# A change to a kernel

A Trainium2 kernel in raw Bass. Each change is traced through the code before it is run; then its result is given, and at the end why.

## The inputs

The reference program's inputs, by name, type and shape:

~~~text
x: float32 [4, 1024, 256]
ctx_1024: float32 [4, 77, 256]
L0_xattn_Wq: float32 [256, 256]
L0_xattn_bq: float32 [256]
L0_xattn_Wk: float32 [256, 256]
L0_xattn_bk: float32 [256]
L0_xattn_Wv: float32 [256, 256]
L0_xattn_bv: float32 [256]
L0_xattn_Wo: float32 [256, 256]
L0_xattn_bo: float32 [256]
L0_ffn_Wg: float32 [256, 8]
L0_ffn_W1: float32 [8, 256, 1024]
L0_ffn_b1: float32 [8, 1024]
L0_ffn_W2: float32 [8, 1024, 256]
L0_ffn_b2: float32 [8, 256]
~~~

## The kernel

This version passes the check below. Parts that the changes do not touch are left out, as marked.

~~~python
from contextlib import ExitStack
import concourse.bass as bass
from concourse import mybir
from concourse.alu_op_type import AluOpType as ALU
F32 = mybir.dt.float32
F32R = mybir.dt.float32r
BF16 = mybir.dt.bfloat16
I32 = mybir.dt.int32
U32 = mybir.dt.uint32
ACT = mybir.ActivationFunctionType
AX_X = mybir.AxisListType.X
P = 128
B, L, D = 4, 1024, 256
S, H = 77, 16
HD = D // H
SCALE = HD ** -0.5
EPS = 1e-5
E, HID, TOPK = 8, 1024, 2
NTOK = B * L
CAP = -(-NTOK * TOPK * 105 // (E * 100))
CH = 512
NCH = NTOK // CH
SUB = CH // P
KC = D // P
GH = 4
NG = H // GH
GROWS = GH * S
TL = [104, 102, 102]
TO = [0, 104, 206]
TW = max(TL)
NT = NG * len(TL)
TT = 120
XC = 3 * TT
NX = -(-CAP // XC)
ROW = D + 1 + E
BIG = 100000.0
KROWS = 3 * 2 * HD + H
T_Q, T_NEGMAX = 1, 8
T_MAX = (3, 3, 4, 4, 5, 6, 7, 7)
T_SPREAD, T_WO, T_X2T, T_LOGITS, T_EX, T_POS = 2, 3, 8, 9, 10, 11
def segments():
    out = []
    for hl in range(GH):
        for j in range(len(TL)):
            lo, hi = max(hl * S, TO[j]), min((hl + 1) * S, TO[j] + TL[j])
            if lo < hi:
                out.append((hl, j, lo - TO[j], lo - hl * S, hi - lo))
    return out
C_ID = 0
C_TRI = C_ID + P
C_SEL = C_TRI + P
C_BLK = C_SEL + 2 * P
C_ON = C_BLK + 8 * S
C_OH = C_ON + 3 * P
C_IO = C_OH + NT * TW
C_EB = C_IO + TOPK * SUB * E
C_START = C_EB + SUB * E
C_N = C_START + E
def constants(np):
# ... lines 60 to 73 left out
    c[:, C_IO:C_IO + TOPK * SUB * E] = np.tile(np.arange(E), TOPK * SUB)
    c[:, C_EB:C_EB + SUB * E] = np.tile(np.arange(E) * CAP + CAP, SUB)
# ... lines 76 to 78 left out
COUNTS = """xn_stats xn_mv xn_ve xn_rs xn_ready xt_psum xt_ready q_psum q_hi q_lo max_psum max_read negmax
    nmt_psum nmt_ready sc_psum p_ready pv_tile ou_ready dt_ready rd_ready rb_psum ot_ready wo_psum
    xr_bias x1_ready x1_stored x2_stats x2_mv x2_ve x2_rs x2_ready tok_ready x2t_psum x2t_ready lg_psum
    top_ready idx_ready idf_ready dif_ready ex_ready den_ready gate0 gate1 oh_ready gw_ready gate_row
    bothb_ready chosen carry_ready carryb_ready pos_psum over place pk_ready destf_ready dest_ready
    tok_row x_loaded xr_loaded kbm_loaded k_loaded0 k_loaded1 v_loaded0 v_loaded1 pool_set""".split()
EXPERT_COUNTS = """w_high w_split b1_loaded xt_psum xt_high xt_low h_psum h_high h_full h_low l2_done
    y_psum b2g_ready y_ready""".split()
def prime(eng, semaphores):
    for one in semaphores:
        eng.sem_inc(one, 1)
def after(count, primed=1):
    return (max(count, 0) if isinstance(count, int) else count) + primed
def scatter(pool, whole, slots, u, c):
    i, r = c // TOPK, c % TOPK
    pool.indirect_dma_start(
        slots[:, :], bass.IndirectOffsetOnAxis(ap=whole["dest"][:].bitcast(U32)[:, u, r, i:i + 1], axis=0),
        whole["row"][:, u, i, :], None, bounds_check=E * CAP - 1, oob_is_err=False).then_inc(whole["s_scat"][u], 16)
def build(nc, x, ctxT, watt, wg, bcols, brows, w1, b1, w2, b2, cst, out):
    slots = nc.dram_tensor("slots", (E * CAP, ROW), F32, kind="Internal").ap()
    with ExitStack() as top:
        sb = lambda name, shape, dt: top.enter_context(nc.sbuf_tensor(name, shape, dt))
        sem = lambda name: top.enter_context(nc.semaphore(name))
        whole = dict(
            cc=sb("cc", [P, C_N], F32), row=sb("row", [P, 2, SUB, ROW], F32), dest=sb("dest", [P, 2, TOPK, SUB], I32),
            w1raw=sb("w1raw", [P, KC, HID], F32), w2raw=sb("w2raw", [P, HID // P, D], F32), s_init=sem("s_init"), s_scat=[sem(f"s_scat{u}") for u in range(2)],
            s={n: sem("s_" + n) for n in COUNTS}, q_stacked=[sem(f"s_q_stacked{u}") for u in range(2)],
            e={n: sem("e_" + n) for n in EXPERT_COUNTS}, s_w=sem("e_weights"),
            x_in=[sem(f"e_x_in{i}") for i in range(NX)], added=[sem(f"e_added{i}") for i in range(NX)])
        passed = {n: sem("passed_" + n) for n in ("act", "dve", "pool")}
        banks = [top.enter_context(nc.psum_tensor(f"bank{i}", [P, 512], F32)) for i in range(8)]
        with ExitStack() as att:
            attention_and_routing(nc, att, whole, passed, banks, slots, x, ctxT, watt, wg, bcols, brows, w1, w2, cst, out)
        with ExitStack() as ffn:
            experts(nc, ffn, whole, passed, banks, slots, w1, b1, w2, b2, out)
def attention_and_routing(nc, ctx, whole, passed, banks, slots, x, ctxT, watt, wg, bcols, brows, w1, w2, cst, out):
    sb = lambda name, shape, dt: ctx.enter_context(nc.sbuf_tensor(name, shape, dt))
    sem = lambda name: ctx.enter_context(nc.semaphore(name))
    cc, s_init, s_scat = whole["cc"], whole["s_init"], whole["s_scat"]
    s, q_stacked = whole["s"], whole["q_stacked"]
    ident = cc[:, C_ID:C_ID + P]
    wq = sb("wq", [P, KC, D], F32)
# ... lines 121 to 126 left out
    kst = sb("kst", [KROWS, NT, TW], F32R)
    vst = sb("vst", [TW, NT, P], F32)
    vf = sb("vf", [S, B, D], F32)
    fill = sb("fill", [P, ROW], F32)
    k_tiles = nc.dram_tensor("k_tiles", (B, P, NT, TW), F32, kind="Internal").ap()
    k_diag = nc.dram_tensor("k_diag", (B, P, 2 * 8 * S), F32, kind="Internal").ap()
    kbm = sb("kbm", [P, 2, 8 * S], F32R)
# ... lines 134 to 151 left out
    NP = 4
    pr = sb("pr", [TW, NP, CH], F32)
    ou = sb("ou", [P, 2, CH], F32)
    dt = sb("dt", [P, CH], F32)
    row, dest = whole["row"], whole["dest"]
    top8 = sb("top8", [P, SUB, 8], F32)
    idx8 = sb("idx8", [P, SUB, 8], U32)
    idf = sb("idf", [P, TOPK, SUB], F32)
# ... lines 160 to 164 left out
    gw = sb("gw", [P, TOPK, SUB, E], F32)
# ... lines 166 to 173 left out
    tok = sb("tok", [P, SUB], I32)
    with ExitStack() as pre:
        psb = lambda name, shape, dt: pre.enter_context(nc.sbuf_tensor(name, shape, dt))
# ... lines 177 to 181 left out
        kl = psb("kl", [P, 2, B * S], F32R)
        kbh = psb("kbh", [P, B, 2, 8 * S], F32R)
        kbl = psb("kbl", [P, B, 2, 8 * S], F32R)
    c_names = """tables ctx wk ident cst wq rest small k v kf kh kl vf fill kbh kbl hot ones_set k_first k_first_low v_first
        diag kept kept_low""".split()
    cs = {n: sem("c_" + n) for n in c_names}
    with ExitStack() as start:
        block = start.enter_context(nc.Block())
        counts = [*s.values(), *q_stacked, *whole["e"].values(), whole["s_w"], *whole["x_in"]]
        @block.sync
        def _(sp):
            sp.dma_start(cx[:], ctxT).then_inc(cs["ctx"], 16)
            sp.dma_start(cc[:, 0:P], cst[:, 0:P]).then_inc(cs["ident"], 16)
        @block.scalar
        def _(act):
            act.dma_start(wkv[:], watt[:, 0:2]).then_inc(cs["wk"], 16)
            act.dma_start(bc[:], bcols).then_inc(cs["wk"], 16)
            act.dma_start(bv_row[:], brows[0:1, :].to_broadcast([P, D])).then_inc(cs["wk"], 16)
            prime(act, counts[4::5])
            act.wait_ge(cs["fill"], 2)
            act.activation(ex[:], half[:], ACT.Exp).then_inc(cs["tables"], 1)
        @block.tensor
        def _(pe):
            prime(pe, counts[0::5] + counts[1::5])
        @block.vector
        def _(dve):
            prime(dve, counts[2::5] + counts[3::5])
        @block.gpsimd
        def _(pool):
            pool.memset(fill[:], 0.0).then_inc(cs["fill"], 1)
            pool.memset(half[:], -0.5).then_inc(cs["fill"], 1)
            pool.wait_ge(cs["fill"], 2)
            pool.memset(fill[:].bitcast(I32)[:, D:D + 1], int(BIG)).then_inc(cs["fill"], 1)
    xr = sb("xr", [P, SUB, D], F32)
    rd = sb("rd", [P, CH], F32)
    ot = sb("ot", [P, 2, CH], F32)
    x1 = sb("x1", [P, SUB, D], F32)
    x2t = sb("x2t", [P, KC, CH], F32)
    QS = 16 * 19
    xv = x.rearrange("(c i p) d -> c p i d", i=SUB, p=P)
    ov = out.rearrange("(c i p) d -> c p i d", i=SUB, p=P)
    SC, PV = banks[4:6], banks[6:8]
    SLOT_ROWS = E * CAP // P
    FILLS = 6
    assert SLOT_ROWS * P * TOPK >= 0
    def steps(eng, step):
        for k in (-2, -1, 0):
            step(eng, k, k % 2, k // 2, True, k >= -1, k >= 0, False)
        with eng.Fori(0, NCH // 2 - 2) as b:
            step(eng, 2 * b + 1, 1, b, True, True, True, True)
            step(eng, 2 * b + 2, 0, b + 1, True, True, True, True)
        for k in range(NCH - 3, NCH + 1):
            step(eng, k, k % 2, k // 2, k < NCH - 2, k < NCH - 1, k < NCH, True)
    def bcast(ap, shape):
        return ap.to_broadcast(shape)
    with ExitStack() as main:
        block = main.enter_context(nc.Block())
        blk = cc[:, C_BLK:C_BLK + 616].rearrange("p (h s) -> p h s", h=8)
        def diagonal(eng, dst, src, b, m, ready):
            eng.tensor_tensor(dst[:, b, m, :].rearrange("p (h s) -> p h s", h=8),
                              src[:, m, b * S:b * S + S].rearrange("p (a s) -> p a s", a=1).to_broadcast([P, 8, S]),
                              blk, ALU.mult).then_inc(ready, 1)
        def first_keys(eng, r, part, loaded):
            for m in range(2):
                for t in range(3):
                    p0, lo = 64 * m + HD * t, GROWS * m + TO[t]
                    eng.dma_start(kst[r:r + 32, 3 * m + t:NT:6, 0:TL[t]].bitcast(F32),
                                  part[p0:p0 + 32, 0, :, lo:lo + TL[t]].bitcast(F32)).then_inc(loaded, 16)
        def keep_keys(eng, r, part, kept):
            for m in range(2):
                for t in range(3):
                    p0, lo = 64 * m + HD * t, GROWS * m + TO[t]
                    for half_ in range(2):
                        eng.dma_start(k_tiles[1:B, r:r + 32, 3 * m + t + 6 * half_, 0:TL[t]].rearrange("b r c -> r b c"),
                                      part[p0:p0 + 32, 1:B, half_, lo:lo + TL[t]].bitcast(F32)).then_inc(kept, 16)
        def values(eng, n, half_, loaded):
            t0, g0 = 6 * half_, 2 * half_
            for hl, t, p0, s0, rows in segments():
                src = vf[s0:s0 + rows, bass.ds(n, 1), 64 * g0:64 * g0 + 128].rearrange("p a (g w) -> p (a g) w", g=2)
                eng.dma_start(vst[p0:p0 + rows, t0 + t:t0 + 6:3, HD * hl:HD * hl + HD],
                              src[:, :, HD * hl:HD * hl + HD]).then_inc(loaded, 16)
        def sync_context(sp):
            sp.dma_start(wq[:], watt[:, 2]).then_inc(cs["wq"], 16)
            sp.dma_start(cc[:, P:C_N], cst[:, P:C_N]).then_inc(cs["cst"], 16)
            for dst, src in ((wo[:], watt[:, 3]), (wgs[:], wg), (bo_row[:], brows[1:2, :].to_broadcast([P, D]))):
                sp.dma_start(dst, src).then_inc(cs["rest"], 16)
            sp.wait_ge(cs["kbh"], 2)
            sp.dma_start(kbm[:].bitcast(F32), kbh[:, 0].bitcast(F32)).then_inc(s["kbm_loaded"], 16)
            for r in (0, 64):
                first_keys(sp, r, kbh, cs["k_first"])
        def pe_context(pe):
            pe.wait_ge(cs["ctx"], 16)
            pe.wait_ge(cs["wk"], 48)
            for m in range(2):
                for kc in range(KC):
                    mm = pe.matmul(banks[m][:, 0:B * S], wkv[:, 0, kc, P * m:P * m + P], cx[:, kc, :],
                                   start=(kc == 0), stop=(kc == KC - 1))
                mm.then_inc(cs["k"], 1)
        def pe_context_values(pe):
            for b in range(B):
                for kc in range(KC):
                    mm = pe.matmul(banks[4 + b][0:S, 0:D], cx[:, kc, b * S:b * S + S], wkv[:, 1, kc, :],
                                   start=(kc == 0), stop=(kc == KC - 1))
                mm.then_inc(cs["v"], 1)
        def act_context(act):
            act.wait_ge(cs["cst"], 16)
            act.activation(kst[96:112, :, :], cc[96:112, C_OH:C_OH + NT * TW].rearrange("p (t w) -> p t w", t=NT),
                           ACT.Copy).then_inc(cs["hot"], 1)
            for g in range(NG):
                act.activation(vst[:, 3 * g:3 * g + 3, :],
                               cc[0:TW, C_ON:C_ON + 3 * P].rearrange("p (j w) -> p j w", j=3), ACT.Copy)\
                   .then_inc(cs["ones_set"], 1)
            act.activation(tri[:], cc[:, C_TRI:C_TRI + P], ACT.Copy).then_inc(cs["small"], 1)
        def dve_context(dve):
# ... lines 296 to 301 left out
                dve.tensor_tensor(kl[:, m, :], kf[:, m, :], kh[:, m, :], ALU.subtract).then_inc(cs["kl"], 1)
# ... lines 303 to 305 left out
            for b in range(B):
                dve.wait_ge(cs["v"], b + 1)
                dve.tensor_tensor(vf[:, b, :], banks[4 + b][0:S, 0:D], bv_row[0:S, :], ALU.add).then_inc(cs["vf"], 1)
        def dve_context_rest(dve):
            for b in range(1, B):
                for m in range(2):
                    diagonal(dve, kbh, kh, b, m, cs["kbh"])
            dve.memset(ones[:], 1.0).then_inc(cs["small"], 1)
            dve.tensor_copy(carry[:], cc[:, C_START:C_START + E]).then_inc(s["carry_ready"], 1)
            dve.wait_ge(s["carry_ready"], after(1))
            dve.tensor_copy(carryb[:], carry[:]).then_inc(s["carryb_ready"], 1)
        def pool_context(pool):
            pool.wait_ge(cs["fill"], 3)
            done = E * CAP // P * P
            for i, (lo, hi) in enumerate(((done, done + 1), (done + 1, E * CAP))):
                pool.dma_start(slots[lo:hi, :], fill[0:hi - lo, :]).then_inc(s_scat[i], 16)
            pool.wait_ge(cs["cst"], 16)
            pool.wait_ge(cs["kl"], 2)
            for m in range(2):
                diagonal(pool, kbl, kl, 0, m, cs["kbl"])
            pool.wait_ge(cs["kbl"], 2)
            first_keys(pool, 32, kbl, cs["k_first_low"])
            pool.wait_ge(cs["vf"], B)
            pool.wait_ge(cs["ones_set"], NG)
            values(pool, 0, 0, cs["v_first"])
            pool.iota(tok[:], pattern=[[P, SUB]], base=0, channel_multiplier=1).then_inc(s["tok_ready"], 1)
            pool.memset(row[:, 1], 0.0).then_inc(s["pool_set"], 1)
            pool.memset(dest[:, 1], int(BIG)).then_inc(s["pool_set"], 1)
        def sync_step(sp, k, u, n, ln_on, a_on, b_on, f_on):
            a, j, v = k + 1, k - 1, 1 - u
            if f_on:
                sp.wait_ge(s["x1_ready"], after(SUB * j))
                sp.dma_start(xr[:], xv[j]).then_inc(s["xr_loaded"], 16)
            if ln_on:
                sp.wait_ge(s["xn_ready"], after(SUB * (a + 1)))
                sp.dma_start(xt[:], xv[a + 1]).then_inc(s["x_loaded"], 16)
            if ln_on and not a_on:
                sync_context(sp)
            if a_on and b_on and u == 1:
                sp.wait_ge(cs["diag"], 16)
                sp.wait_ge(s["max_psum"], after(SUB * NG * a))
                sp.dma_start(kbm[:].bitcast(F32).rearrange("p m c -> p (m c)"), k_diag[n + 1])\
                  .then_inc(s["kbm_loaded"], 16)
            if b_on and f_on and u == 0:
                stationary(sp, k, n, 1)
            if a_on:
                sp.wait_ge(s["q_lo"], after(2 * (a + 1)))
                sp.wait_ge(s["sc_psum"], after(NT * k))
                for m in range(2):
                    for t in range(3):
                        p0, place_ = 64 * m + HD * t, 2 * (3 * m + t)
                        for r, src in ((0, qh), (32, qh), (64, ql)):
                            sp.dma_start(qs[r:r + 32, v, place_:place_ + 2, :].bitcast(F32),
                                         src[p0:p0 + 32].bitcast(F32)).then_inc(q_stacked[v], 16)
            if f_on:
                sp.wait_ge(s["x1_ready"], after(SUB * (j + 1)))
                sp.dma_start(ov[j], x1[:]).then_inc(s["x1_stored"], 16)
            if a_on:
                sp.wait_ge(s["nmt_ready"], after(a + 1))
                sp.dma_start(qs[96:112, v, :, :].bitcast(F32),
                             bcast(nmt[:].bitcast(F32).rearrange("h (a c) -> h a c", a=1), [H, NT, CH])).then_inc(q_stacked[v], 16)
            if a_on and u == 1:
                if b_on:
                    stationary(sp, a, n + 1, 0)
                else:
                    sp.wait_ge(cs["vf"], B)
                    sp.wait_ge(cs["ones_set"], NG)
                    values(sp, 0, 1, s["v_loaded1"])
                    sp.wait_ge(cs["kbh"], 2 * B)
                    sp.dma_start(k_diag[1:B].rearrange("b p c -> p b c"),
                                 kbh[:, 1:B].bitcast(F32).rearrange("p b m c -> p b (m c)")).then_inc(cs["diag"], 16)
                    for r in (0, 64):
                        keep_keys(sp, r, kbh, cs["kept"])
            if a_on and not f_on:
                for part in range(FILLS * (k + 1) // 2, FILLS * (k + 2) // 2):
                    lo, hi = SLOT_ROWS * part // FILLS, SLOT_ROWS * (part + 1) // FILLS
                    sp.dma_start(slots[lo * P:hi * P, :].rearrange("(n p) r -> p n r", p=P),
                                 bcast(fill[:].rearrange("p (a r) -> p a r", a=1), [P, hi - lo, ROW])).then_inc(s_init, 16)
        def stationary(sp, c, n, half):
            t0 = 6 * half
            sp.wait_ge(cs["kept"], 16 * 24)
            sp.wait_ge(cs["kept_low"], 16 * 12)
            sp.wait_ge(s["sc_psum"], after(NT * (c - 1) + t0 + 6))
            for t in range(3):
                sp.dma_start(kst[0:96, t0 + t:t0 + 6:3, 0:TL[t]].bitcast(F32),
                             k_tiles[n, 0:96, t0 + t:t0 + 6:3, 0:TL[t]]).then_inc(s[f"k_loaded{half}"], 16)
            sp.wait_ge(s["pv_tile"], after(NT * (c - 1) + t0 + 6))
            values(sp, n, half, s[f"v_loaded{half}"])
        @block.sync
        def _(sp):
            steps(sp, sync_step)
            sp.dma_start(whole["w1raw"][:], w1[0]).then_inc(whole["s_w"], 16)
            sp.dma_start(whole["w2raw"][:], w2[0]).then_inc(whole["s_w"], 16)
            sp.wait_ge(s["x1_stored"], after(16 * NCH))
# ... lines 400 to 412 left out
        def pe_values(pe, k, n, t, first):
            g, w = t // 3, TL[t % 3]
            if t % 3 == 0:
                pe.wait_ge(s["ou_ready"], after(NG * k + g - 1))
            if first and t == 0:
                pe.wait_ge(cs["v_first"], 16 * 6)
            if t in (0, 6):
                pe.wait_ge(s[f"v_loaded{t // 6}"], after(16 * 6 * (n + t // 6)))
            pe.wait_ge(s["p_ready"], after(NT * k + t + 1))
            pe.matmul(PV[g % 2][:], vst[0:w, t, :], pr[0:w, t % NP, :], start=(t % 3 == 0), stop=(t % 3 == 2))\
              .then_inc(s["pv_tile"], 1)
        def pe_maxima(pe, a, ba, pair):
            for c in (2 * pair, 2 * pair + 1):
                i, g = c // NG, c % NG
                if c == 0:
                    pe.wait_ge(s["kbm_loaded"], after(16 * (ba + 1)))
                if c < 2:
                    pe.wait_ge(s["q_lo"], after(2 * (a + 1)))
                else:
                    pe.wait_ge(s["max_read"], after(SUB * NG * a + c - 1))
                pe.matmul(banks[2 + c % 2][:, 0:GROWS], qh[:, g // 2, P * i:P * i + P],
                          kbm[:, g // 2, GROWS * (g % 2):GROWS * (g % 2) + GROWS],
                          start=True, stop=True).then_inc(s["max_psum"], 1)
# ... lines 436 to 516 left out
        def _(pe):
            pe_context(pe)
            steps(pe, pe_step)
        def act_group(act, k, g):
            act.wait_ge(s["pv_tile"], after(NT * k + 3 * g + 3))
            act.wait_ge(s["rd_ready"], after(k))
            act.activation(dt[32 * g:32 * g + 32, :], PV[g % 2][64:96, :], ACT.Copy).then_inc(s["dt_ready"], 1)
            act.wait_ge(s["ot_ready"], after(2 * k))
            act.activation(ou[64 * (g % 2):64 * (g % 2) + 64, g // 2, :], PV[g % 2][0:64, :], ACT.Copy)\
               .then_inc(s["ou_ready"], 1)
# ... lines 527 to 565 left out
        def _(act):
            steps(act, act_step)
        def statistics(dve, src, c, stats, name, tiles):
            for i in tiles:
                if name == "x2":
                    dve.wait_ge(s["x1_ready"], after(SUB * c + i + 1))
                dve.wait_ge(s[name + "_mv"], after(SUB * c))
                dve.bn_stats(stats[:, i, :], src[:, i, :]).then_inc(s[name + "_stats"], 1)
        def aggregate(dve, c, stats, moments, name):
            dve.wait_ge(s[name + "_ready"], after(SUB * c))
            dve.wait_ge(s[name + "_stats"], after(SUB * (c + 1)))
            dve.sem_inc(passed["dve"], 1)
            for i in range(SUB):
                dve.bn_aggr(moments[:, i, :], stats[:, i, :]).then_inc(s[name + "_mv"], 1)
        def maxima(dve, a, pair):
            for c in (2 * pair, 2 * pair + 1):
                i, g = c // NG, c % NG
                dve.wait_ge(s["max_psum"], after(SUB * NG * a + c + 1))
                dve.tensor_reduce(mx[:, i, GH * g:GH * g + GH],
                                  banks[2 + c % 2][:, 0:GROWS].rearrange("p (h s) -> p h s", h=GH),
                                  AX_X, ALU.max).then_inc(s["max_read"], 1)
        def dve_step(dve, k, u, n, ln_on, a_on, b_on, f_on):
# ... lines 588 to 624 left out
            if a_on:
# ... lines 626 to 628 left out
                dve.wait_ge(s["nmt_psum"], after(a))
                dve.tensor_scalar(nm[:], mx[:], -1.0, None, ALU.mult).then_inc(s["negmax"], 1)
            if f_on:
                dve.wait_ge(s["x2_rs"], after(j + 1))
                dve.wait_ge(s_scat[v], after(16 * SUB * TOPK * n, 16))
                for i in range(SUB):
                    dve.tensor_scalar(row[:, v, i, 0:D], x1[:, i, :], mv2[:, i, 0:1], rs2[:, i:i + 1],
                                      ALU.subtract, ALU.mult).then_inc(s["x2_ready"], 1)
                dve.wait_ge(s["tok_ready"], after(j + 1))
                dve.tensor_copy(row[:].bitcast(I32)[:, v, :, D], tok[:]).then_inc(s["tok_row"], 1)
            if ln_on:
                dve.wait_ge(s["x_loaded"], after(16 * (a + 2)))
                statistics(dve, xt, a + 1, st, "xn", range(SUB))
                aggregate(dve, a + 1, st, mv, "xn")
            if f_on:
                dve.wait_ge(s["tok_row"], after(j + 1))
                dve.tensor_scalar(tok[:], tok[:], CH, None, ALU.add).then_inc(s["tok_ready"], 1)
                choose(dve, j)
            if ln_on:
# ... lines 648 to 687 left out
        def route(dve, j, v):
# ... lines 689 to 711 left out
            dve.tensor_tensor(over[:], ranks, cc[:, C_EB:C_EB + 32].rearrange("p (i e) -> p i e", e=E),
                              ALU.is_ge).then_inc(s["over"], 1)
            dve.wait_ge(s["gw_ready"], after(j + 1))
            dve.tensor_tensor(row[:, v, :, D + 1:ROW], gw[:, 0], gw[:, 1], ALU.add).then_inc(s["gate_row"], 1)
            dve.wait_ge(s["over"], after(j + 1))
            dve.wait_ge(s["pk_ready"], after(j))
            dve.scalar_tensor_tensor(out=place[:], in0=over[:], scalar=BIG, in1=ranks, op0=ALU.mult, op1=ALU.add)\
# ... lines 719 to 731 left out
        def _(dve):
            steps(dve, dve_step)
        def pool_step(pool, k, u, n, ln_on, a_on, b_on, f_on):
            a, j = k + 1, k - 1
            if f_on:
                pool.wait_ge(s["xr_loaded"], after(16 * (j + 1)))
                pool.tensor_tensor(xr[:], xr[:], bcast(bo_row[:].rearrange("p (a d) -> p a d", a=1), [P, SUB, D]),
                                   ALU.add).then_inc(s["xr_bias"], 1)
                pool.wait_ge(s_init, 16 * FILLS)
                pool.wait_ge(s["pool_set"], after(2))
                pool.wait_ge(s["tok_row"], after(j))
                pool.wait_ge(s["gate_row"], after(j))
                pool.wait_ge(s["dest_ready"], after(j))
                pool.sem_inc(passed["pool"], 1)
                for c in range(SUB * TOPK):
                    scatter(pool, whole, slots, u, c)
                variance_root(pool, j, mv2, ve2, rs2, "x2")
            if ln_on:
                variance_root(pool, a + 1, mv, ve, rs, "xn")
                if not a_on:
                    pool_context(pool)
                elif not b_on:
                    for b in range(1, B):
                        for m in range(2):
                            diagonal(pool, kbl, kl, b, m, cs["kbl"])
                    pool.wait_ge(cs["kbl"], 2 * B)
                    keep_keys(pool, 32, kbl, cs["kept_low"])
        def variance_root(pool, c, moments, plus, root, name):
            pool.wait_ge(s[name + "_rs"], after(c))
            pool.wait_ge(s[name + "_mv"], after(SUB * (c + 1)))
            pool.sem_inc(passed["pool"], 1)
            pool.tensor_scalar(plus[:], moments[:, :, 1], EPS, None, ALU.add).then_inc(s[name + "_ve"], 1)
            pool.wait_ge(s[name + "_ve"], after(c + 1))
            pool.wait_ge(s[name + "_ready"], after(SUB * c))
            pool.tensor_tensor(root[:], plus[:], half[:], ALU.pow).then_inc(s[name + "_rs"], 1)
        @block.gpsimd
        def _(pool):
            steps(pool, pool_step)
def experts(nc, ctx, whole, passed, banks, slots, w1, b1, w2, b2, out):
    sb = lambda name, shape, dt: ctx.enter_context(nc.sbuf_tensor(name, shape, dt))
    ident = whole["cc"][:, C_ID:C_ID + P]
    w1raw, w2raw = whole["w1raw"], whole["w2raw"]
    MT = HID // P
    sizes = [[min(TT, CAP - XC * c - TT * t) for t in range(3)] for c in range(NX)]
    STEPS = NX * MT
# ... lines 777 to 780 left out
    w2l = [sb(f"w2l{i}", [P, MT, D], F32R) for i in range(2)]
    b1s = sb("b1s", [P, E, MT], F32)
    b2r = sb("b2r", [TT, E, D], F32)
    xin = [sb(f"xin{i}", [TT, 3, ROW], F32) for i in range(NX)]
    xh = sb("xh", [P, 2, KC, XC], F32R)
    xl = sb("xl", [P, 2, KC, XC], F32R)
    NH = 4
# ... lines 788 to 790 left out
    b2g = sb("b2g", [TT, 2, 3, D], F32)
    ys = sb("ys", [TT, 2, 3, D], F32)
    XT, HB, YB = banks[0:2], [banks[2], banks[3], banks[7]], banks[4:7]
    s, x_in, added, s_w = whole["e"], whole["x_in"], whole["added"], whole["s_w"]
    block = ctx.enter_context(nc.Block())
    def pairs(eng, turn):
        with eng.Fori(0, E // 2 - 1) as b:
            turn(eng, b, False)
        turn(eng, E // 2 - 1, True)
    def chunks(b, last):
        for eo in range(2):
            for c in range(NX):
                e = 2 * b + eo
                yield e, eo, c, NX * e + c, not (last and eo == 1 and c == NX - 1)
    def gate_of(e, c, t, z):
        return xin[c][0:z, t, bass.ds(D + 1 + e, 1)]
    def sync_pair(sp, b, last):
        for e, eo, c, q, _ in chunks(b, last):
            sp.wait_ge(added[c], after(48 * e, 16))
            lo, two, z = e * CAP + XC * c, 2 * TT, sizes[c][2]
            front = slots[bass.ds(lo, two), :].rearrange("(t p) r -> p t r", p=TT)
            sp.dma_start(xin[c][:, 0:2, :], front).then_inc(x_in[c], 16)
            sp.dma_start(xin[c][0:z, 2, :], slots[bass.ds(lo + two, z), :]).then_inc(x_in[c], 16)
            if c == 0 and not (last and eo == 1):
                sp.wait_ge(s["w_split"], after(2 * (e + 1)))
                sp.dma_start(w1raw[:], w1[e + 1]).then_inc(s_w, 16)
                sp.dma_start(w2raw[:], w2[e + 1]).then_inc(s_w, 16)
    @block.sync
    def _(sp):
        sp.dma_start(b1s[:], b1).then_inc(s["b1_loaded"], 16)
        for u in range(2):
            sp.wait_ge(whole["s_scat"][u], after(16 * SUB * TOPK * (NCH // 2 + u), 16))
        pairs(sp, sync_pair)
    def transpose_x(pe, e, c, q):
        pe.wait_ge(x_in[c], after(32 * (e + 1)))
        for kc in range(KC):
            for t, z in enumerate(sizes[c]):
                mm = pe.transpose(XT[kc][:, TT * t:TT * t + z], xin[c][0:z, t, P * kc:P * kc + P], ident[0:z, 0:z])
            mm.then_inc(s["xt_psum"], 1)
    def layer1(pe, e, eo, c, q, m):
        n, at, g = sum(sizes[c]), MT * c + m, STEPS * e + MT * c + m
        o = HB[at % 3][:, 0:n]
# ... lines 833 to 861 left out
        for e, eo, c, q, follows in chunks(b, last):
# ... lines 863 to 870 left out
        for one in behind:
            layer2(pe, *one)
    @block.tensor
    def _(pe):
        transpose_x(pe, 0, 0, 0)
        pairs(pe, pe_pair)
    def round_x(act, c, q, x0):
        n = sum(sizes[c])
        act.wait_ge(s["h_psum"], after(MT * (q - 1)))
        for kc in range(KC):
            act.wait_ge(s["xt_psum"], after(KC * q + kc + 1))
            act.activation(xh[:, x0, kc, 0:n], XT[kc][:, 0:n], ACT.Copy).then_inc(s["xt_high"], 1)
    def act_pair(act, b, last):
        for e, eo, c, q, follows in chunks(b, last):
# ... lines 885 to 896 left out
    def _(act):
        act.wait_ge(s["b1_loaded"], after(16))
        round_x(act, 0, 0, 0)
        pairs(act, act_pair)
    def split_weights(dve, e, eo, part):
        raw, high, low = ((w1raw, w1h, w1l), (w2raw, w2h, w2l))[part // 2]
        if part % 2 == 0:
            dve.wait_ge(s_w, after(32 * (e + 1)))
            dve.wait_ge(s["l2_done"], after(STEPS * (e - 1)))
            dve.tensor_copy(high[eo][:], raw[:]).then_inc(s["w_high"], 1)
        else:
            dve.wait_ge(s["w_high"], after(2 * e + part // 2 + 1))
            dve.tensor_tensor(low[eo][:], raw[:], high[eo][:], ALU.subtract).then_inc(s["w_split"], 1)
    def rest_x(dve, c, q, x0):
        n = sum(sizes[c])
        for kc in range(KC):
            dve.wait_ge(s["xt_high"], after(KC * q + kc + 1))
            dve.tensor_tensor(xl[:, x0, kc, 0:n], XT[kc][:, 0:n], xh[:, x0, kc, 0:n], ALU.subtract)\
               .then_inc(s["xt_low"], 1)
    def outputs(dve, e, eo, c, q):
        y0 = (NX * eo + c) % 2
        dve.wait_ge(s["l2_done"], after(MT * (q + 1)))
        dve.wait_ge(s["b2g_ready"], after(3 * (q + 1)))
        if c >= 2:
            dve.wait_ge(added[c - 2], after(48 * (e + 1), 16))
        else:
            dve.wait_ge(added[c + 1], after(48 * e, 16))
        for t, z in enumerate(sizes[c]):
            dve.scalar_tensor_tensor(out=ys[0:z, y0, t, :], in0=YB[t][0:z, 0:D], scalar=gate_of(e, c, t, z),
                                     in1=b2g[0:z, y0, t, :], op0=ALU.mult, op1=ALU.add).then_inc(s["y_ready"], 1)
    def dve_pair(dve, b, last):
        behind = None
        for e, eo, c, q, follows in chunks(b, last):
# ... lines 930 to 944 left out
    def _(dve):
        for part in range(4):
            split_weights(dve, 0, 0, part)
        rest_x(dve, 0, 0, 0)
        pairs(dve, dve_pair)
    def pool_pair(pool, b, last):
        for e, eo, c, q, _ in chunks(b, last):
            y0 = (NX * eo + c) % 2
            pool.wait_ge(s["y_ready"], after(3 * q))
            pool.wait_ge(x_in[c], after(32 * (e + 1)))
            pool.sem_inc(passed["pool"], 1)
            for t, z in enumerate(sizes[c]):
                pool.tensor_tensor(b2g[0:z, y0, t, :], b2r[0:z, e, :], gate_of(e, c, t, z).to_broadcast([z, D]),
                                   ALU.mult).then_inc(s["b2g_ready"], 1)
            for t, z in enumerate(sizes[c]):
                if t == 0 and c == 0:
                    for before in range(NX):
                        pool.wait_ge(added[before], after(48 * e, 16))
                pool.wait_ge(s["y_ready"], after(3 * q + t + 1))
                pool.sem_inc(passed["pool"], 1)
                pool.indirect_dma_start(
                    out[:, :], bass.IndirectOffsetOnAxis(ap=xin[c][0:z, t, D:D + 1].bitcast(U32), axis=0),
                    ys[0:z, y0, t, :], None, bounds_check=NTOK - 1, oob_is_err=False,
                    compute_op=ALU.add).then_inc(added[c], 16)
    @block.gpsimd
    def _(pool):
        for c in range(SUB * TOPK):
            scatter(pool, whole, slots, (NCH - 1) % 2, c)
        part = TT // NX
        for c in range(NX):
            pool.dma_start(b2r[part * c:part * c + part], b2[:, :].rearrange("(a e) d -> a e d", a=1)
                           .to_broadcast([part, E, D])).then_inc(added[c], 16)
        for c in range(NX):
            pool.wait_ge(added[c], 16)
        pairs(pool, pool_pair)
        for c in range(NX):
            pool.wait_ge(added[c], after(48 * E, 16))
def kernel(**inputs):
    import numpy as np
# ... lines 984 to 987 left out
    rows = lambda w: w.reshape(-1, P, w.shape[-1]).transpose(1, 0, 2)
# ... lines 989 to 1004 left out
    aps = {k: nc.dram_tensor(k, v.shape, F32, kind="ExternalInput").ap() for k, v in arrays.items()}
    out = nc.dram_tensor("out", (NTOK, D), F32, kind="ExternalOutput").ap()
# ... lines 1007 to 1010 left out
~~~

## The check

Each version is built for the chip and then run in the instruction-level simulator with its race detector on. The run must end, and the outputs must be finite and agree with the reference within bounds. A version can fail by a data race, a semaphore race, a deadlock, NaN or inf, wrong values, a read of memory that it has not written, or a refusal by the build. The simulator fills memory that was never written with NaN and refuses most reads of bytes that still belong to an earlier tile.

## Change 1, to the kernel above

~~~diff
--- before.py
+++ after.py
@@ -32,7 +32,7 @@
 TT = 120
 XC = 3 * TT
 NX = -(-CAP // XC)
-ROW = D + 1 + E
+ROW = D + E
 BIG = 100000.0
 KROWS = 3 * 2 * HD + H
 T_Q, T_NEGMAX = 1, 8
@@ -82,39 +82,41 @@
     top_ready idx_ready idf_ready dif_ready ex_ready den_ready gate0 gate1 oh_ready gw_ready gate_row
     bothb_ready chosen carry_ready carryb_ready pos_psum over place pk_ready destf_ready dest_ready
     tok_row x_loaded xr_loaded kbm_loaded k_loaded0 k_loaded1 v_loaded0 v_loaded1 pool_set""".split()
-EXPERT_COUNTS = """w_high w_split b1_loaded xt_psum xt_high xt_low h_psum h_high h_full h_low l2_done
+EXPERT_COUNTS = """w_high w_split b1_loaded xt_psum xt_high xt_low h_psum h_high h_full h_low x_clear l2_done
     y_psum b2g_ready y_ready""".split()
 def prime(eng, semaphores):
     for one in semaphores:
         eng.sem_inc(one, 1)
 def after(count, primed=1):
     return (max(count, 0) if isinstance(count, int) else count) + primed
-def scatter(pool, whole, slots, u, c):
+def scatter(pool, whole, slot_token, u, c):
     i, r = c // TOPK, c % TOPK
     pool.indirect_dma_start(
-        slots[:, :], bass.IndirectOffsetOnAxis(ap=whole["dest"][:].bitcast(U32)[:, u, r, i:i + 1], axis=0),
-        whole["row"][:, u, i, :], None, bounds_check=E * CAP - 1, oob_is_err=False).then_inc(whole["s_scat"][u], 16)
+        slot_token[:, :], bass.IndirectOffsetOnAxis(ap=whole["dest"][:].bitcast(U32)[:, u, r, i:i + 1], axis=0),
+        whole["number"][:, u, i:i + 1], None, bounds_check=E * CAP - 1, oob_is_err=False).then_inc(whole["s_scat"][u], 16)
 def build(nc, x, ctxT, watt, wg, bcols, brows, w1, b1, w2, b2, cst, out):
-    slots = nc.dram_tensor("slots", (E * CAP, ROW), F32, kind="Internal").ap()
+    slot_token = nc.dram_tensor("slot_token", (E * CAP, 1), I32, kind="Internal").ap()
+    rows = nc.dram_tensor("rows", (NTOK, ROW), F32, kind="Internal").ap()
     with ExitStack() as top:
         sb = lambda name, shape, dt: top.enter_context(nc.sbuf_tensor(name, shape, dt))
         sem = lambda name: top.enter_context(nc.semaphore(name))
         whole = dict(
-            cc=sb("cc", [P, C_N], F32), row=sb("row", [P, 2, SUB, ROW], F32), dest=sb("dest", [P, 2, TOPK, SUB], I32),
-            w1raw=sb("w1raw", [P, KC, HID], F32), w2raw=sb("w2raw", [P, HID // P, D], F32), s_init=sem("s_init"), s_scat=[sem(f"s_scat{u}") for u in range(2)],
+            cc=sb("cc", [P, C_N], F32), number=sb("number", [P, 2, SUB], I32), dest=sb("dest", [P, 2, TOPK, SUB], I32),
+            w1raw=sb("w1raw", [P, KC, HID], F32), w2raw=sb("w2raw", [P, HID // P, D], F32), row_stored=[sem(f"s_row_stored{u}") for u in range(2)], s_scat=[sem(f"s_scat{u}") for u in range(2)],
             s={n: sem("s_" + n) for n in COUNTS}, q_stacked=[sem(f"s_q_stacked{u}") for u in range(2)],
             e={n: sem("e_" + n) for n in EXPERT_COUNTS}, s_w=sem("e_weights"),
-            x_in=[sem(f"e_x_in{i}") for i in range(NX)], added=[sem(f"e_added{i}") for i in range(NX)])
+            x_in=[sem(f"e_x_in{i}") for i in range(NX)],
+            tok_in=[sem(f"e_tok_in{i}") for i in range(NX)], added=[sem(f"e_added{i}") for i in range(NX)])
         passed = {n: sem("passed_" + n) for n in ("act", "dve", "pool")}
         banks = [top.enter_context(nc.psum_tensor(f"bank{i}", [P, 512], F32)) for i in range(8)]
         with ExitStack() as att:
-            attention_and_routing(nc, att, whole, passed, banks, slots, x, ctxT, watt, wg, bcols, brows, w1, w2, cst, out)
+            attention_and_routing(nc, att, whole, passed, banks, slot_token, rows, x, ctxT, watt, wg, bcols, brows, w1, w2, cst, out)
         with ExitStack() as ffn:
-            experts(nc, ffn, whole, passed, banks, slots, w1, b1, w2, b2, out)
-def attention_and_routing(nc, ctx, whole, passed, banks, slots, x, ctxT, watt, wg, bcols, brows, w1, w2, cst, out):
+            experts(nc, ffn, whole, passed, banks, slot_token, rows, w1, b1, w2, b2, out)
+def attention_and_routing(nc, ctx, whole, passed, banks, slot_token, rows, x, ctxT, watt, wg, bcols, brows, w1, w2, cst, out):
     sb = lambda name, shape, dt: ctx.enter_context(nc.sbuf_tensor(name, shape, dt))
     sem = lambda name: ctx.enter_context(nc.semaphore(name))
-    cc, s_init, s_scat = whole["cc"], whole["s_init"], whole["s_scat"]
+    cc, s_scat, row_stored = whole["cc"], whole["s_scat"], whole["row_stored"]
     s, q_stacked = whole["s"], whole["q_stacked"]
     ident = cc[:, C_ID:C_ID + P]
     wq = sb("wq", [P, KC, D], F32)
@@ -127,7 +129,7 @@
     kst = sb("kst", [KROWS, NT, TW], F32R)
     vst = sb("vst", [TW, NT, P], F32)
     vf = sb("vf", [S, B, D], F32)
-    fill = sb("fill", [P, ROW], F32)
+    nobody = sb("nobody", [32, E * CAP // 32], I32)
     k_tiles = nc.dram_tensor("k_tiles", (B, P, NT, TW), F32, kind="Internal").ap()
     k_diag = nc.dram_tensor("k_diag", (B, P, 2 * 8 * S), F32, kind="Internal").ap()
     kbm = sb("kbm", [P, 2, 8 * S], F32R)
@@ -153,7 +155,8 @@
     pr = sb("pr", [TW, NP, CH], F32)
     ou = sb("ou", [P, 2, CH], F32)
     dt = sb("dt", [P, CH], F32)
-    row, dest = whole["row"], whole["dest"]
+    row = sb("row", [P, 2, SUB, ROW], F32)
+    dest, number = whole["dest"], whole["number"]
     top8 = sb("top8", [P, SUB, 8], F32)
     idx8 = sb("idx8", [P, SUB, 8], U32)
     idf = sb("idf", [P, TOPK, SUB], F32)
@@ -187,7 +190,7 @@
     cs = {n: sem("c_" + n) for n in c_names}
     with ExitStack() as start:
         block = start.enter_context(nc.Block())
-        counts = [*s.values(), *q_stacked, *whole["e"].values(), whole["s_w"], *whole["x_in"]]
+        counts = [*s.values(), *q_stacked, *whole["e"].values(), whole["s_w"], *whole["tok_in"], *row_stored]
         @block.sync
         def _(sp):
             sp.dma_start(cx[:], ctxT).then_inc(cs["ctx"], 16)
@@ -208,10 +211,8 @@
             prime(dve, counts[2::5] + counts[3::5])
         @block.gpsimd
         def _(pool):
-            pool.memset(fill[:], 0.0).then_inc(cs["fill"], 1)
+            pool.memset(nobody[:], int(BIG)).then_inc(cs["fill"], 1)
             pool.memset(half[:], -0.5).then_inc(cs["fill"], 1)
-            pool.wait_ge(cs["fill"], 2)
-            pool.memset(fill[:].bitcast(I32)[:, D:D + 1], int(BIG)).then_inc(cs["fill"], 1)
     xr = sb("xr", [P, SUB, D], F32)
     rd = sb("rd", [P, CH], F32)
     ot = sb("ot", [P, 2, CH], F32)
@@ -220,10 +221,8 @@
     QS = 16 * 19
     xv = x.rearrange("(c i p) d -> c p i d", i=SUB, p=P)
     ov = out.rearrange("(c i p) d -> c p i d", i=SUB, p=P)
+    rv = rows.rearrange("(c i p) d -> c p i d", i=SUB, p=P)
     SC, PV = banks[4:6], banks[6:8]
-    SLOT_ROWS = E * CAP // P
-    FILLS = 6
-    assert SLOT_ROWS * P * TOPK >= 0
     def steps(eng, step):
         for k in (-2, -1, 0):
             step(eng, k, k % 2, k // 2, True, k >= -1, k >= 0, False)
@@ -310,15 +309,18 @@
             for b in range(1, B):
                 for m in range(2):
                     diagonal(dve, kbh, kh, b, m, cs["kbh"])
+            for b in range(1, B):
+                for m in range(2):
+                    diagonal(dve, kbl, kl, b, m, cs["kbl"])
             dve.memset(ones[:], 1.0).then_inc(cs["small"], 1)
             dve.tensor_copy(carry[:], cc[:, C_START:C_START + E]).then_inc(s["carry_ready"], 1)
             dve.wait_ge(s["carry_ready"], after(1))
             dve.tensor_copy(carryb[:], carry[:]).then_inc(s["carryb_ready"], 1)
         def pool_context(pool):
-            pool.wait_ge(cs["fill"], 3)
-            done = E * CAP // P * P
-            for i, (lo, hi) in enumerate(((done, done + 1), (done + 1, E * CAP))):
-                pool.dma_start(slots[lo:hi, :], fill[0:hi - lo, :]).then_inc(s_scat[i], 16)
+            pool.wait_ge(cs["fill"], 2)
+            table = slot_token.rearrange("(p n) o -> p (n o)", p=32)
+            for i in range(2):
+                pool.dma_start(table[16 * i:16 * i + 16], nobody[16 * i:16 * i + 16]).then_inc(s_scat[i], 16)
             pool.wait_ge(cs["cst"], 16)
             pool.wait_ge(cs["kl"], 2)
             for m in range(2):
@@ -329,7 +331,7 @@
             pool.wait_ge(cs["ones_set"], NG)
             values(pool, 0, 0, cs["v_first"])
             pool.iota(tok[:], pattern=[[P, SUB]], base=0, channel_multiplier=1).then_inc(s["tok_ready"], 1)
-            pool.memset(row[:, 1], 0.0).then_inc(s["pool_set"], 1)
+            pool.memset(number[:, 1], 0).then_inc(s["pool_set"], 1)
             pool.memset(dest[:, 1], int(BIG)).then_inc(s["pool_set"], 1)
         def sync_step(sp, k, u, n, ln_on, a_on, b_on, f_on):
             a, j, v = k + 1, k - 1, 1 - u
@@ -342,7 +344,7 @@
             if ln_on and not a_on:
                 sync_context(sp)
             if a_on and b_on and u == 1:
-                sp.wait_ge(cs["diag"], 16)
+                sp.wait_ge(cs["diag"], 16 * (B - 1))
                 sp.wait_ge(s["max_psum"], after(SUB * NG * a))
                 sp.dma_start(kbm[:].bitcast(F32).rearrange("p m c -> p (m c)"), k_diag[n + 1])\
                   .then_inc(s["kbm_loaded"], 16)
@@ -372,15 +374,15 @@
                     sp.wait_ge(cs["ones_set"], NG)
                     values(sp, 0, 1, s["v_loaded1"])
                     sp.wait_ge(cs["kbh"], 2 * B)
-                    sp.dma_start(k_diag[1:B].rearrange("b p c -> p b c"),
-                                 kbh[:, 1:B].bitcast(F32).rearrange("p b m c -> p b (m c)")).then_inc(cs["diag"], 16)
-                    for r in (0, 64):
-                        keep_keys(sp, r, kbh, cs["kept"])
-            if a_on and not f_on:
-                for part in range(FILLS * (k + 1) // 2, FILLS * (k + 2) // 2):
-                    lo, hi = SLOT_ROWS * part // FILLS, SLOT_ROWS * (part + 1) // FILLS
-                    sp.dma_start(slots[lo * P:hi * P, :].rearrange("(n p) r -> p n r", p=P),
-                                 bcast(fill[:].rearrange("p (a r) -> p a r", a=1), [P, hi - lo, ROW])).then_inc(s_init, 16)
+                    sp.dma_start(k_diag[1].rearrange("p (m c) -> p m c", m=2), kbh[:, 1].bitcast(F32)).then_inc(cs["diag"], 16)
+                    keep_keys(sp, 0, kbh, cs["kept"])
+            if b_on and not f_on:
+                for b in range(2, B):
+                    sp.dma_start(k_diag[b].rearrange("p (m c) -> p m c", m=2), kbh[:, b].bitcast(F32)).then_inc(cs["diag"], 16)
+                keep_keys(sp, 64, kbh, cs["kept"])
+            if f_on:
+                sp.wait_ge(s["gate_row"], after(j + 1))
+                sp.dma_start(rv[j], row[:, v]).then_inc(row_stored[v], 16)
         def stationary(sp, c, n, half):
             t0 = 6 * half
             sp.wait_ge(cs["kept"], 16 * 24)
@@ -631,11 +633,12 @@
             if f_on:
                 dve.wait_ge(s["x2_rs"], after(j + 1))
                 dve.wait_ge(s_scat[v], after(16 * SUB * TOPK * n, 16))
+                dve.wait_ge(row_stored[v], after(16 * (n - 1) if u == 0 else 16 * n))
                 for i in range(SUB):
                     dve.tensor_scalar(row[:, v, i, 0:D], x1[:, i, :], mv2[:, i, 0:1], rs2[:, i:i + 1],
                                       ALU.subtract, ALU.mult).then_inc(s["x2_ready"], 1)
                 dve.wait_ge(s["tok_ready"], after(j + 1))
-                dve.tensor_copy(row[:].bitcast(I32)[:, v, :, D], tok[:]).then_inc(s["tok_row"], 1)
+                dve.tensor_copy(number[:, v], tok[:]).then_inc(s["tok_row"], 1)
             if ln_on:
                 dve.wait_ge(s["x_loaded"], after(16 * (a + 2)))
                 statistics(dve, xt, a + 1, st, "xn", range(SUB))
@@ -712,7 +715,7 @@
             dve.tensor_tensor(over[:], ranks, cc[:, C_EB:C_EB + 32].rearrange("p (i e) -> p i e", e=E),
                               ALU.is_ge).then_inc(s["over"], 1)
             dve.wait_ge(s["gw_ready"], after(j + 1))
-            dve.tensor_tensor(row[:, v, :, D + 1:ROW], gw[:, 0], gw[:, 1], ALU.add).then_inc(s["gate_row"], 1)
+            dve.tensor_tensor(row[:, v, :, D:ROW], gw[:, 0], gw[:, 1], ALU.add).then_inc(s["gate_row"], 1)
             dve.wait_ge(s["over"], after(j + 1))
             dve.wait_ge(s["pk_ready"], after(j))
             dve.scalar_tensor_tensor(out=place[:], in0=over[:], scalar=BIG, in1=ranks, op0=ALU.mult, op1=ALU.add)\
@@ -737,23 +740,20 @@
                 pool.wait_ge(s["xr_loaded"], after(16 * (j + 1)))
                 pool.tensor_tensor(xr[:], xr[:], bcast(bo_row[:].rearrange("p (a d) -> p a d", a=1), [P, SUB, D]),
                                    ALU.add).then_inc(s["xr_bias"], 1)
-                pool.wait_ge(s_init, 16 * FILLS)
+                pool.wait_ge(s_scat[0], 16)
+                pool.wait_ge(s_scat[1], 16)
                 pool.wait_ge(s["pool_set"], after(2))
                 pool.wait_ge(s["tok_row"], after(j))
-                pool.wait_ge(s["gate_row"], after(j))
                 pool.wait_ge(s["dest_ready"], after(j))
                 pool.sem_inc(passed["pool"], 1)
                 for c in range(SUB * TOPK):
-                    scatter(pool, whole, slots, u, c)
+                    scatter(pool, whole, slot_token, u, c)
                 variance_root(pool, j, mv2, ve2, rs2, "x2")
             if ln_on:
                 variance_root(pool, a + 1, mv, ve, rs, "xn")
                 if not a_on:
                     pool_context(pool)
                 elif not b_on:
-                    for b in range(1, B):
-                        for m in range(2):
-                            diagonal(pool, kbl, kl, b, m, cs["kbl"])
                     pool.wait_ge(cs["kbl"], 2 * B)
                     keep_keys(pool, 32, kbl, cs["kept_low"])
         def variance_root(pool, c, moments, plus, root, name):
@@ -767,7 +767,7 @@
         @block.gpsimd
         def _(pool):
             steps(pool, pool_step)
-def experts(nc, ctx, whole, passed, banks, slots, w1, b1, w2, b2, out):
+def experts(nc, ctx, whole, passed, banks, slot_token, rows, w1, b1, w2, b2, out):
     sb = lambda name, shape, dt: ctx.enter_context(nc.sbuf_tensor(name, shape, dt))
     ident = whole["cc"][:, C_ID:C_ID + P]
     w1raw, w2raw = whole["w1raw"], whole["w2raw"]
@@ -781,6 +781,7 @@
     w2l = [sb(f"w2l{i}", [P, MT, D], F32R) for i in range(2)]
     b1s = sb("b1s", [P, E, MT], F32)
     b2r = sb("b2r", [TT, E, D], F32)
+    tkn = [sb(f"tkn{i}", [TT, 3], I32) for i in range(NX)]
     xin = [sb(f"xin{i}", [TT, 3, ROW], F32) for i in range(NX)]
     xh = sb("xh", [P, 2, KC, XC], F32R)
     xl = sb("xl", [P, 2, KC, XC], F32R)
@@ -791,7 +792,7 @@
     b2g = sb("b2g", [TT, 2, 3, D], F32)
     ys = sb("ys", [TT, 2, 3, D], F32)
     XT, HB, YB = banks[0:2], [banks[2], banks[3], banks[7]], banks[4:7]
-    s, x_in, added, s_w = whole["e"], whole["x_in"], whole["added"], whole["s_w"]
+    s, x_in, tok_in, added, s_w = whole["e"], whole["x_in"], whole["tok_in"], whole["added"], whole["s_w"]
     block = ctx.enter_context(nc.Block())
     def pairs(eng, turn):
         with eng.Fori(0, E // 2 - 1) as b:
@@ -803,14 +804,14 @@
                 e = 2 * b + eo
                 yield e, eo, c, NX * e + c, not (last and eo == 1 and c == NX - 1)
     def gate_of(e, c, t, z):
-        return xin[c][0:z, t, bass.ds(D + 1 + e, 1)]
+        return xin[c][0:z, t, bass.ds(D + e, 1)]
     def sync_pair(sp, b, last):
         for e, eo, c, q, _ in chunks(b, last):
             sp.wait_ge(added[c], after(48 * e, 16))
             lo, two, z = e * CAP + XC * c, 2 * TT, sizes[c][2]
-            front = slots[bass.ds(lo, two), :].rearrange("(t p) r -> p t r", p=TT)
-            sp.dma_start(xin[c][:, 0:2, :], front).then_inc(x_in[c], 16)
-            sp.dma_start(xin[c][0:z, 2, :], slots[bass.ds(lo + two, z), :]).then_inc(x_in[c], 16)
+            sp.dma_start(tkn[c][:, 0:2], slot_token[bass.ds(lo, two), :].rearrange("(t p) o -> p (t o)", p=TT),
+                         allow_slow_non_contiguous=True).then_inc(tok_in[c], 16)
+            sp.dma_start(tkn[c][0:z, 2:3], slot_token[bass.ds(lo + two, z), :]).then_inc(tok_in[c], 16)
             if c == 0 and not (last and eo == 1):
                 sp.wait_ge(s["w_split"], after(2 * (e + 1)))
                 sp.dma_start(w1raw[:], w1[e + 1]).then_inc(s_w, 16)
@@ -820,9 +821,10 @@
         sp.dma_start(b1s[:], b1).then_inc(s["b1_loaded"], 16)
         for u in range(2):
             sp.wait_ge(whole["s_scat"][u], after(16 * SUB * TOPK * (NCH // 2 + u), 16))
+            sp.wait_ge(whole["row_stored"][u], after(16 * NCH // 2))
         pairs(sp, sync_pair)
     def transpose_x(pe, e, c, q):
-        pe.wait_ge(x_in[c], after(32 * (e + 1)))
+        pe.wait_ge(x_in[c], 48 * (e + 1))
         for kc in range(KC):
             for t, z in enumerate(sizes[c]):
                 mm = pe.transpose(XT[kc][:, TT * t:TT * t + z], xin[c][0:z, t, P * kc:P * kc + P], ident[0:z, 0:z])
@@ -947,11 +949,21 @@
             split_weights(dve, 0, 0, part)
         rest_x(dve, 0, 0, 0)
         pairs(dve, dve_pair)
+    def gather(pool, e, c):
+        pool.wait_ge(tok_in[c], after(32 * (e + 1)))
+        pool.sem_inc(passed["pool"], 1)
+        for t, z in enumerate(sizes[c]):
+            pool.indirect_dma_start(
+                xin[c][0:z, t, :], None, rows[:, :],
+                bass.IndirectOffsetOnAxis(ap=tkn[c][0:z, t:t + 1].bitcast(U32), axis=0),
+                bounds_check=NTOK - 1, oob_is_err=False).then_inc(x_in[c], 16)
     def pool_pair(pool, b, last):
         for e, eo, c, q, _ in chunks(b, last):
+            if not (last and eo == 1 and c > NX - 3):
+                gather(pool, e + (c + 2) // NX, (c + 2) % NX)
             y0 = (NX * eo + c) % 2
             pool.wait_ge(s["y_ready"], after(3 * q))
-            pool.wait_ge(x_in[c], after(32 * (e + 1)))
+            pool.wait_ge(x_in[c], 48 * (e + 1))
             pool.sem_inc(passed["pool"], 1)
             for t, z in enumerate(sizes[c]):
                 pool.tensor_tensor(b2g[0:z, y0, t, :], b2r[0:z, e, :], gate_of(e, c, t, z).to_broadcast([z, D]),
@@ -963,19 +975,24 @@
                 pool.wait_ge(s["y_ready"], after(3 * q + t + 1))
                 pool.sem_inc(passed["pool"], 1)
                 pool.indirect_dma_start(
-                    out[:, :], bass.IndirectOffsetOnAxis(ap=xin[c][0:z, t, D:D + 1].bitcast(U32), axis=0),
+                    out[:, :], bass.IndirectOffsetOnAxis(ap=tkn[c][0:z, t:t + 1].bitcast(U32), axis=0),
                     ys[0:z, y0, t, :], None, bounds_check=NTOK - 1, oob_is_err=False,
                     compute_op=ALU.add).then_inc(added[c], 16)
     @block.gpsimd
     def _(pool):
         for c in range(SUB * TOPK):
-            scatter(pool, whole, slots, (NCH - 1) % 2, c)
+            scatter(pool, whole, slot_token, (NCH - 1) % 2, c)
         part = TT // NX
         for c in range(NX):
             pool.dma_start(b2r[part * c:part * c + part], b2[:, :].rearrange("(a e) d -> a e d", a=1)
                            .to_broadcast([part, E, D])).then_inc(added[c], 16)
+        for one in xin:
+            pool.memset(one[:], 0.0).then_inc(s["x_clear"], 1)
+        pool.wait_ge(s["x_clear"], after(NX))
         for c in range(NX):
             pool.wait_ge(added[c], 16)
+        for c in range(2):
+            gather(pool, 0, c)
         pairs(pool, pool_pair)
         for c in range(NX):
             pool.wait_ge(added[c], after(48 * E, 16))
~~~

### Trace

1. The diff, hunk by hunk.
 - `ROW` goes from 265 to 264: the token column leaves.
 - `x_clear` is added. `scatter` now moves one int32 from `number[:, u, i:i+1]` to `slot_token`.
 - DRAM `slots` splits into `slot_token` [8608,1] and `rows` [4096,264].
 - `row` moves to the attention stack. `number`, `row_stored` and `tok_in` are new; `s_init` goes.
 - `fill` becomes `nobody` [32,269]. The primed list loses `x_in` and gains `tok_in` and `row_stored`.
 - `kbl` diagonals for b=1..3 move from Pool to DVE.
 - The table fill uses two DMAs on `s_scat`.
 - The `diag` and `kept` DMAs are divided over k=-1 and k=0. SP stores `row` to `rows`.
 - DVE waits on `row_stored`. Pool drops its `gate_row` wait.
 - Experts load `tkn`, then Pool gathers `xin`, which is first cleared. `x_in` waits become `48 * (e + 1)`.

2. Shapes. CAP = ceil(860160/800) = 1076, NX = 3, and sizes are 120,120,120 twice and then 120,120,116. E*CAP = 8608 = 32*269, so `table` covers every slot, 16 partitions per DMA. `nobody` is memset before `pool.wait_ge(cs["fill"], 2)`. Exactly two increments remain on `fill`, and ACT's wait for 2 also covers `half`.

3. Can a scatter pass a table fill? Each fill adds 16 to its own `s_scat[i]`. Pool waits both at 16 before its first scatter at k=1, and no scatter precedes it, so only the fills can meet these waits. The k=1 scatter uses slot 1, where `dest` is BIG and `number` is 0. Both are covered by `pool_set` after(2), so it is a bounds-skipped dummy.

4. `number` reuse. At k=2, v=1 and n=1: DVE waits `s_scat[1]` at 128+16 = 144, the fill plus the eight dummy scatters. At k=3, v=0: `s_scat[0]` at 144 covers k=2's scatters. Pool waits `tok_row` after(j), so at k=2 (j=1) chunk 0's copy is complete. `number` stays in `whole`, which the final scatter in `experts` needs.

5. `row` reuse. Stores to v=0 happen at k=1,3,5,7 and to v=1 at k=2,4,6,8.
 - k=3: u=1, n=1, wait 1+16, met by the k=1 store.
 - k=4: u=0, n=2, wait 1+16, met by the k=2 store.
 - k=7: n=3, wait 49 = 1+three stores. k=8: n=4, wait 49 likewise.
 - k=2: n=1, wait 1, the prime only.
 The final SP wait is 1+64 per parity, four stores each. The store waits `gate_row` after(j+1). That gate column comes after the top-k choice for the same chunk; the PE part of the route is left out.

6. `row` is now in memory that `experts` reuses. Can the last store still be reading it? The k=8 store is issued last, and its completion wait sits in the experts' SP program. Gathers depend on `tok_in`, which SP issues only after both `row_stored` waits. Writes of `xh`, `xl`, `b2g` and `ys` all follow gathered data. The unguarded early writers are weight splits, `b1s`, `b2r` and the `xin` clears. In the experts' allocation order these reach about 8*8192 (if the unseen weight splits match the `w2l` shape) + 256 + 8192 + 36 + 9504, roughly 83.5 KB. `row` sits after `qs` (2*12*512*4 = 49152, if allocated in the omitted lines ahead), `kst`, `vst`, `vf`, `kbm`, `pr`, `ou`, `dt`, `wq`, `qh` and `ql`. That estimate passes 90 KB, so no overlap is found, though the exact address rests on omitted lines.

7. Longer life of `kbh`. `pre` closes before `xr`, `rd`, `ot`, `x1`, `x2t` are allocated, so those 18432 bytes lie over the pre tensors. The k=0 DMAs read only `kbh` b=1..3. `kl` is 2464 bytes and each `kbh` b slice is 4928, so b=1 starts 7392 bytes after the omitted tensors. Those appear to hold `cx` 2464, `wkv` 4096, `kf` and `kh` 2464 each and `bv_row` 1024: about 12.5 KB. Thus b=1 begins near 19.9 KB, beyond 18432.

8. Counts. `keep_keys` issues 12 DMAs; row 0 at k=-1 and row 64 at k=0 give the 24 that `stationary` awaits from k=1. `diag` gets one at k=-1 and two at k=0, 48 in all, as waited at k=1.

9. `kbl` on two engines. Could DVE's six increments meet Pool's `wait_ge(cs["kbl"], 2)` in `pool_context` at k=-2? It depends on where `dve_step` calls `dve_context_rest`, which is left out. If it runs at k=-1 after DVE has consumed that step's `xn_rs`, Pool has already passed its wait of 2. If earlier, the two producers mix. The same placement decides whether DVE's unguarded read of `kl`, its own earlier output, is ordered. The Trainium skill warns that DVE's drain alone does not make a same-engine read-after-write safe. No printed line convicts it; this stays open.

10. Experts' counters. `x_in` is no longer primed and the waits are plain 48(e+1), matching three gathers of 16. `tok_in` is primed: 1+32(e+1), two loads. `x_clear` is primed and waits 1+3, so clears precede gathers.

11. Reuse of `tkn` and `xin`. SP reloads `tkn[c]` after `added[c]` reaches 48e+16, so the previous scatter-adds that read those indices are done. They followed `y_ready`, so gate reads, transposes and b2g are done too. BIG indices exceed 4095: the gather skips them, leaving zeros or older finite rows, and the output add skips the same rows.

12. Deadlock? Pool gathers two chunks ahead. At (e-1,2) it gathers (e,1) before b2g of (e-1,2). For e up to 6, SP issues that `tkn` load only after `w_split` 2(e+1), DVE's split of e's weights. `dve_pair` is left out; a `behind` variable suggests outputs lag a chunk, so outputs(e-1,2) would come after the splits. The last turn gathers only (7,2) at c=0 and stops for c=1,2.

13. Operand legality. Indirect DMAs stay on Pool. DVE writes `kbl` with the same form as `kbh`. The int32 copies of `tok` stay below 2^24. Semaphores grow by five net.

14. Weighing. The riskiest new accesses are the DVE `kbl` diagonals, whose order rests on an unseen call. After that comes the last `row` store, closed by the `row_stored` waits ahead of `tok_in`. No certain fault appears on printed lines, so the forecast is a pass, with a semaphore or data race over `kbl`/`kl` as the main doubt.

Verdict before the run: it passes the check (chance of passing: 66 in 100).

### Result

The version passed the check.

## Why change 1 passed

A near version deadlocked:

~~~text
DeadlockException: Deadlock detected!
simulate(): machine quiescent with 21 timeline(s) still parked — deadlock:
  core 0 I-4488: parked on SemWait { wait: SyncWait { sync_type: semaphore, id: 188, ant_name: Some("e_x_in0"), wait_mode: sem_ge_imm, wait_value: Some(48), wait_reg: None }, receive_overhead_ns: 29 }
  core 0 I-6479: parked on SemWait { wait: SyncWait { sync_type: semaphore, id: 175, ant_name: Some("e_xt_psum"), wait_mode: sem_ge_imm, wait_value: Some(2), wait_reg: None }, receive_overhead_ns: 8 }
[cut]
~~~

From that version to this one:

~~~diff
--- before.py
+++ after.py
@@ -983,15 +983,15 @@
         for c in range(SUB * TOPK):
             scatter(pool, whole, slot_token, (NCH - 1) % 2, c)
-        for one in xin:
-            pool.memset(one[:], 0.0).then_inc(s["x_clear"], 1)
-        pool.wait_ge(s["x_clear"], after(NX))
-        for c in range(2):
-            gather(pool, 0, c)
         part = TT // NX
         for c in range(NX):
             pool.dma_start(b2r[part * c:part * c + part], b2[:, :].rearrange("(a e) d -> a e d", a=1)
                            .to_broadcast([part, E, D])).then_inc(added[c], 16)
+        for one in xin:
+            pool.memset(one[:], 0.0).then_inc(s["x_clear"], 1)
+        pool.wait_ge(s["x_clear"], after(NX))
         for c in range(NX):
             pool.wait_ge(added[c], 16)
+        for c in range(2):
+            gather(pool, 0, c)
         pairs(pool, pool_pair)
         for c in range(NX):
~~~

The pass depends most on how `experts` starts. At e=0 `sync_pair` runs `sp.wait_ge(added[c], after(48 * e, 16))`, a wait for 16, before it loads `tkn[c]`. The only increments that can supply that 16 are the `b2r` DMAs, `.then_inc(added[c], 16)`, on Pool. `gather` begins with `pool.wait_ge(tok_in[c], after(32 * (e + 1)))`, which is 33: one prime plus two loads of 16. The order is therefore `b2r`, then `added`, then SP's `tkn` load, then `tok_in`, then `gather`. The passing version issues `b2r` first and gathers last.

The near version called `gather(pool, 0, c)` above the `b2r` loop. Pool would wait for `tok_in[0]`, SP for `added[0]`, and the `b2r` DMAs sat behind Pool's own wait. The message shows the consequence. `e_x_in0` is parked at 48, likely PE's `transpose_x`. `e_xt_psum` is parked at 2, likely ACT's first `round_x`, since the prime gives 1. The Pool and SP waits are not in the printed part of the message; the code gives them. The rule comes from the code: a queue's wait must not depend on a later instruction of that same queue. A hang of the near version on a chip is not run.

The trace in hindsight. The forecast was right, but the decisive place was not traced. Step 12 asks about deadlock only from (e-1,2) onward and never sets the first gathers against the `b2r` increments. Step 11 states the `48e+16` wait without asking who supplies the first 16.

Step 12 is false in "The last turn gathers only (7,2)": the last `turn` covers experts 6 and 7 and gathers (6,2), (7,0), (7,1) and (7,2); only expert 7's part is (7,2) alone. The other counts recompute.

Steps 5, 6, 7, 9 and 12 rest in part on left-out lines. For this run the result settles the `kbl`/`kl` doubt of step 9, the overlap doubts of 6 and 7 (not their byte estimates), and the deadlock doubt over the unseen `dve_pair` in 12. It settles nothing about the chip.

To carry over. When a change adds a wait at the start of a queue's program, trace the first trip back through the other queues to the instruction that supplies the count, and check that it is not issued behind that wait on the same queue.
